# A change to a kernel

A Trainium2 kernel in raw Bass. Each change is traced through the code before it is run; then its result is given, and at the end why.

## The inputs

From the reference program:

~~~python
kernel_name = 'mk_flamingo_gated_d1_seqx_r8_b3f39c'
~~~

The reference program's inputs, by name, type and shape:

~~~text
x: float32 [16, 128, 256]
ctx_2048: float32 [16, 128, 256]
g_xattn: float32 [1]
g_ffn: float32 [1]
L0_xattn_ssm_kernel: float32 [16, 256]
L0_xattn_D: float32 [16]
L0_ffn_w_router: float32 [256, 32]
L0_ffn_corr_bias: float32 [32]
L0_ffn_gate_w: float32 [32, 256, 176]
L0_ffn_up_w: float32 [32, 256, 176]
L0_ffn_down_w: float32 [32, 176, 256]
L0_ffn_sh_gate_w: float32 [256, 352]
L0_ffn_sh_up_w: float32 [256, 352]
L0_ffn_sh_down_w: float32 [352, 256]
~~~

## The kernel

This version passes the check below. Parts that the changes do not touch are left out, as marked.

~~~python
import numpy as np
import concourse.bass as bass
from concourse import mybir
from contextlib import ExitStack
P = 128
B, HD, L = 16, 128, 256
NH, DH = 16, 8
BLK = L // P
GB = 4
NG = B // GB
HALF = NH // 2
NP = DH * (DH + 1) // 2
# ... lines 13 to 17 left out
M = 176
MH = M // 2
SHM = 2 * M
SHP = -(-SHM // P)
SHP_AT = [min(c * P, SHM - P) for c in range(SHP)]
T = B * HD
KC = L // P
# ... lines 25 to 33 left out
WGU_E = KC * 2 * M
# ... lines 35 to 37 left out
CTX_AT = EARLY * WGU_E
TOE_AT = CTX_AT + NG * BLK * HD * GB
XN_AT = TOE_AT + NH * L
PROD_AT = XN_AT + GB * L
PROD_H = BLK * HALF * NP * GB
CONV_AT = PROD_AT + 2 * PROD_H
CONV_H = HALF * BLK * NP * GB
PARTS = 4
assert BLK * GB * 2 * P <= CONV_H
Z_AT = CONV_AT + 2 * CONV_H
Z_SIZE = CELLS * DH * DH
TMP_AT = Z_AT + Z_SIZE
TMP_SIZE = 2432
WIDE_AT = TMP_AT + TMP_SIZE - 3 * P
WIDE_A_AT = WIDE_AT - 2 * P
# ... lines 53 to 61 stand in the diff
WD_MID = (TMP_AT - WD_AT) // WD_E // 2 * 2
WD_LAST = (X2T_AT - WD_AT) // WD_E // 2 * 2
assert WD_AT <= CONV_AT
WORK = 2048
NX = 4
NPICK = 24
YR = 16
XT_AT = 0
SG_AT = XT_AT + 2 * L
H_AT = SG_AT + 2 * M
HT_AT = H_AT + 2 * M
MASK_AT = HT_AT + 2 * L
TW_AT = MASK_AT + 2 * E
TE_AT = TW_AT + NPICK
assert TE_AT + NTILES <= WORK and NX <= GB
S = 3
# ... lines 78 to 83 left out
KNOWN = (NG - 1) * GB
# ... lines 85 to 90 left out
IN_RANGE = "the tile table is made on the chip with every value clamped to its range"
def build(nc, x, ctx_t, toeplitz, g_xattn, g_ffn, skip_d, w_router, corr_bias,
# ... lines 93 to 100 left out
    with ctx:
        def sb(name, shape, dt=fp32):
            return ctx.enter_context(nc.sbuf_tensor(name, shape, dt))
        def sem(name):
            return ctx.enter_context(nc.semaphore(name))
        arena_at = -(-nc.sbuf_base // 32) * 32
        arena = sb("arena", [P, ARENA])
# ... lines 108 to 111 left out
        shgu_sb = sb("shgu_sb", [P, KC, 2 * SHM])
        shd_sb = sb("shd_sb", [P, SHP, L])
# ... lines 114 to 118 left out
        ident = sb("ident", [P, P])
        bias_sb = sb("bias_sb", [P, E])
        skip_sb = sb("skip_sb", [P, NH])
        gates = sb("gates", [P, 2])
        before_b = sb("before_b", [P, P], bf16)
        ones_b = sb("ones_b", [P, P], bf16)
        mask_b = sb("mask_b", [P, NG, GB, E], bf16)
# ... lines 126 to 142 left out
        bank = [ctx.enter_context(nc.psum_tensor(f"bank{i}", [P, 512], fp32)) for i in range(8)]
        def win(t, at, dims, parts=P):
            return bass.AP(t, at, [[int(np.prod(t.shape[1:])), parts]] + [list(d) for d in dims])
        pay = [payload[:, :, :], payload_2[:, :, :]]
        router_sb = win(arena, ROUTER_AT, [[E, KC], [1, E]])
# ... lines 148 to 154 left out
        consts_done = sem("consts_done")
        iota_done = sem("iota_done")
        toe_done = sem("toe_done")
        tanh_done = sem("tanh_done")
        blank_done = sem("blank_done")
        blanks_stored = sem("blanks_stored")
        table_steps = sem("table_steps")
        norm_others_done = sem("norm_others_done")
        vstep = sem("vector_steps")
        norm_x_done, norm_done, xn_ready, qT_ready, q_ready = sem("norm_x_done"), sem("norm_done"), sem("xn_ready"), sem("qT_ready"), sem("q_ready")
        products_ready, conv_ready, conv_copied = sem("products_ready"), sem("conv_ready"), sem("conv_copied")
        pairs_summed, attn_ready = sem("pairs_summed"), sem("attn_ready")
        x2_ready, x2T_ready, x2T_copied = sem("x2_ready"), sem("x2T_ready"), sem("x2T_copied")
        logits_ready, scores_ready = sem("logits_ready"), sem("scores_ready")
        mask_ready, rank_ready, slots_ready = sem("mask_ready"), sem("rank_ready"), sem("slots_ready")
# ... lines 170 to 176 stand in the diff
        counts_ready, meta_ready, meta_spread, tables_ready = (
            sem("counts_ready"), sem("meta_ready"), sem("meta_spread"), sem("tables_ready"))
        meta_a_ready, meta_a_spread, tables_a_ready = sem("meta_a_ready"), sem("meta_a_spread"), sem("tables_a_ready")
        last_blank_stored = sem("last_blank_stored")
        early_in, last_in = sem("early_weights_in"), sem("last_weights_in")
        late_in = [sem(f"late_weights_in{i}") for i in range(2)]
        t_loaded = [sem(f"tile_loaded{i}") for i in range(NX)]
        t_xT, t_x, t_gu, t_silu, t_h = sem("t_xT"), sem("t_x"), sem("t_gu"), sem("t_silu"), sem("t_h")
        t_hT, t_hT_copied, t_y, t_y_copied = sem("t_hT"), sem("t_hT_copied"), sem("t_y"), sem("t_y_copied")
        t_masked, t_picked = sem("t_masked"), sem("t_picked")
        all_added = sem("all_added")
        t_added = [sem(f"tile_added{i}") for i in range(NX)]
        sums_in = [[sem(f"sum{i}_in{c}") for c in range(len(CHUNKS))] for i in range(S)]
        f_added, f_done = sem("final_added"), sem("final_done")
        out_stored = sem("out_stored")
# ... lines 192 to 199 left out
        def table_value(eng, table, at, high):
            return nc.values_load_multi_w_load_instructions(
                table[0:1, bass.ds(at, 1)], engines=[eng.engine], min_val=0, max_val=high,
# ... lines 203 to 206 left out
                return
            with eng.If(last <= n):
                ending(n)
            with eng.Else():
                next_block(n + 1)
                more_blocks(eng, last, n + 1, ending, next_block)
        tile_e = win(work, TE_AT, [[1, NTILES]])
        xT_half = lambda t, k: win(work, XT_AT + t % 2 * L + k * P, [[1, P]])
        hT_half = lambda t, c: win(work, HT_AT + t % 2 * L + c * P, [[1, P]], parts=MH)
        y_at = [(blank, 0)]
        y_at += [(b, i * L) for b, n in ((q_sb, 4), (shgu_sb, 5), (shd_sb, SHP), (shout, GB - 1)) for i in range(n)]
        y_row = lambda t: win(*y_at[t % YR], [[1, L]])
        pick_w = lambda t: win(work, TW_AT + t % NPICK, [[1, 1]])
        def shout_at(b):
# ... lines 221 to 226 stand in the diff
        def pairs(s, d):
            return win(arena, PROD_AT + s * PROD_H + PAIR_AT[d],
                       [[HALF * GB * NP, BLK], [NP, HALF * GB], [1, DH - d]])
        def load_up(eng, a, b, done):
            eng.dma_start(wgu[:, a * WGU_E:b * WGU_E].rearrange("p (e n) -> p e n", n=2 * WGU_E),
                          w_gu[a // 2:b // 2].rearrange("e p n -> p e n")).then_inc(done, 16)
        def load_down(eng, a, b, done):
            eng.dma_start(wd[:, a * WD_E:b * WD_E].rearrange("p (e n) -> p e n", n=2 * WD_E),
                          w_down[a // 2:b // 2].rearrange("e p n -> p e n")).then_inc(done, 16)
        GATES_IN, REST_IN = 16 * 2, 16 * 6
        def load_toe(eng, s):
            eng.dma_start(win(arena, TOE_AT + s * HALF * L, [[1, HALF * L]]),
                          toeplitz[:, s * HALF * L:(s + 1) * HALF * L]).then_inc(toe_in[s], 16)
        V_FIRST, V_LOOP = 28, 31
        @block.sync
        def _(sp):
# ... lines 243 to 247 left out
            sp.dma_start(win(arena, CTX_AT + CG, [[CG, NG - 1], [1, CG]]),
                         ctx_t[1:NG].rearrange("g p n -> p g n")).then_inc(rest_in, 16)
            sp.dma_start(bias_sb[:, :], corr_bias.partition_broadcast(P)).then_inc(rest_in, 16)
            sp.dma_start(router_sb[:, :, :], w_router.rearrange("(c p) e -> p c e", p=P)).then_inc(rest_in, 16)
            sp.dma_start(shgu_sb[:, :, 0:SHM], sh_gu[0].rearrange("(c p) m -> p c m", p=P)).then_inc(rest_in, 16)
            sp.dma_start(shgu_sb[:, :, SHM:2 * SHM], sh_gu[1].rearrange("(c p) m -> p c m", p=P)).then_inc(rest_in, 16)
            sp.dma_start(shd_sb[:, 0:SHP, :], sh_down.rearrange("(c p) n -> p c n", p=P)).then_inc(rest_in, 16)
# ... lines 255 to 264 left out
            def store_shared(g):
                for b in range(GB):
                    sp.wait_ge(sh_copied, g * GB + b + 1)
                    sp.dma_start(sums[0:T, :].rearrange("(p n) c -> p n c", n=B)[:, bass.ds(g * GB + b, 1), :],
                                 win(*shout_at(b), [[L, 1], [1, L]])).then_inc(sh_stored[b], 16)
            for g in range(NG - 2):
# ... lines 271 to 275 left out
            sp.wait_ge(conv_ready, NG * NH)
            for i, e in enumerate(range(EARLY, E, 2)):
                piece(i, load_up, e, e + 2)
            sp.wait_ge(attn_ready, 2 * NG)
            for i, e in enumerate(range(0, WD_MID, DOWN_PIECE)):
                piece(UP_PIECES + i, load_down, e, min(e + DOWN_PIECE, WD_MID))
            store_shared(NG - 2)
# ... lines 283 to 294 left out
            sp.wait_ge(payload_free, NG)
# ... lines 296 to 300 left out
            sp.wait_ge(payload_free, NG + 1)
# ... lines 302 to 313 left out
        def _(pool):
# ... lines 315 to 320 left out
            nc.gpsimd.memset(ident[:, :], 0.0)
            nc.gpsimd.memset(before_b[:, :], 0.0)
            link(nc.gpsimd.memset(ones_b[:, :], 1.0))
            nc.gpsimd.affine_select(out=ident[:, :], in_=ident[:, :], compare_op=ALU.not_equal, fill=1.0,
# ... lines 325 to 332 left out
            nc.gpsimd.tensor_scalar(list_b[:, :], iota_e[:, :], float(LIST // P), None, ALU.mult)
            link(nc.gpsimd.tensor_scalar(tile_at[:, :], iota_e[:, 0:T // P], float(P), None, ALU.mult))
            link(nc.gpsimd.tensor_scalar(tok_id[:, :], win(lane_dump, 0, [[0, B]]), float(B), None, ALU.mult))
            for p in pay:
                nc.gpsimd.memset(p[:, :, SCORE_END:ROW], 0.0)
            link(nc.gpsimd.tensor_tensor(tok_id[:, :], tok_id[:, :], iota_e[:, 0:B], ALU.add))
            nc.gpsimd.memset(blank[:, :], 0.0).then_inc(consts_done, 1)
            pool.wait_ge(consts_done, 1)
            nc.gpsimd.tensor_copy(blank[:, TOK_AT:TOK_AT + 1], dump[:, :]).then_inc(blank_done, 1)
            pool.wait_ge(blanks_stored, 48)
            pool.sem_inc(payload_free, 1)
            for g in range(NG):
                pool.wait_ge(slots_ready, g + 1)
                pool.sem_inc(held, 1)
                for b in range(GB):
                    for k in range(TOPK):
                        sent = (g * GB + b) * TOPK + k
                        if sent >= AHEAD:
# ... lines 351 to 357 stand in the diff
                            lists, bass.IndirectOffsetOnAxis(ap=slots[:, g % 2, b, k:k + 1], axis=0),
                            pay[g % 2][:, b, :], None).then_inc(scattered[sent % AHEAD], 16)
                for landed in scattered:
                    pool.wait_ge(landed, (g + 1) * (GB * TOPK // AHEAD * 16))
                pool.sem_inc(payload_free, 1)
            def add_tile(t):
                pool.wait_ge(t_y_copied, t + 1)
                pool.wait_ge(t_picked, t + 1)
                if t >= S:
                    pool.wait_ge(t_added[(t - S) % NX], nth(t - S))
                pool.sem_inc(held, 1)
                nc.gpsimd.indirect_dma_start(
                    sums, bass.IndirectOffsetOnAxis(ap=dest[:, t % NPICK:t % NPICK + 1], axis=0),
                    y_row(t), None, compute_op=ALU.add).then_inc(t_added[t % NX], 16)
# ... lines 372 to 380 left out
            for stored in sh_stored:
                pool.wait_ge(stored, 16 * (NG - 1))
# ... lines 383 to 389 left out
        def _(act):
            act.dma_start(skip_sb[:, :], skip_d.partition_broadcast(P)).then_inc(skip_in, 16)
            act.dma_start(gates[:, 0:1], g_xattn.partition_broadcast(P)).then_inc(gates_in, 16)
            act.dma_start(gates[:, 1:2], g_ffn.partition_broadcast(P)).then_inc(gates_in, 16)
            load_toe(act, 0)
            act.wait_ge(rows_in, 16)
            load_toe(act, 1)
            act.wait_ge(iota_done, 6)
            act.wait_ge(skip_in, 16)
            def scale_identity(s):
                for h in range(s * HALF, (s + 1) * HALF):
                    last = nc.scalar.activation(win(work, h * P, [[1, P]]), ident[:, :], ACT.Identity,
                                                scale=skip_sb[:, h:h + 1])
                last.then_inc(skip_done, 1)
            scale_identity(0)
            def group(g, attend, route):
                def empty_conv(heads):
                    for h in heads:
# ... lines 408 to 424 stand in the diff
                    else:
                        act.wait_ge(norm_x_done, 1)
                    for b in range(GB):
                        scale, bias = (norm_x[:, i, bass.ds((g + 1) * GB + b, 1)] for i in range(2))
                        last = nc.scalar.activation(win(arena, XN_AT + b * L, [[1, L]]), rows[:, bass.ds((g + 1) * GB + b, 1), :],
                                                    ACT.Identity, bias=bias, scale=scale)
                        if b % 2:
                            last.then_inc(xn_ready, 1)
                    if not route:
                        scale_identity(1)
                    for p in range(2):
                        act.wait_ge(qT_ready, (g + 1) * 2 + p + 1)
                        for b in range(2):
                            last = nc.scalar.copy(
                                win(q_sb, (2 * p + b) * DH, [[DH * GB, BLK], [BLK * DH * GB, NH], [1, DH]]),
# ... lines 440 to 447 stand in the diff
                    copy_shared(g - 1, GB - 1)
                if route:
                    act.wait_ge(norm_done, g + 1)
                    act.wait_ge(payload_free, max(1, g))
                    act.sem_inc(held, 1)
                    for b in range(GB):
                        last = nc.scalar.activation(pay[g % 2][:, b, 0:L], rows[:, bass.ds(g * GB + b, 1), :],
                                                    ACT.Identity, bias=norm[:, 1, b:b + 1], scale=norm[:, 0, b:b + 1])
                        if b % 2:
                            last.then_inc(x2_ready, 1)
                    for p in range(2):
                        act.wait_ge(x2T_ready, g * 2 + p + 1)
                        nc.scalar.copy(win(arena, X2T_AT + p * 512, [[1, 512]]), bank[p][:, :]).then_inc(x2T_copied, 1)
                    if attend:
                        empty_conv(range(HALF + 2, HALF + 4))
                    nc.scalar.activation(spare[:, :], lane[:, :], ACT.Sigmoid)
                    act.wait_ge(logits_ready, g + 1)
                    nc.scalar.activation(pay[g % 2][:, :, SCORE_AT:SCORE_END], win(bank[4], 0, [[E, GB], [1, E]]),
                                         ACT.Sigmoid).then_inc(scores_ready, 1)
                    silu(0)
# ... lines 468 to 479 stand in the diff
            nc.scalar.activation(gates[:, :], gates[:, :], ACT.Tanh).then_inc(tanh_done, 1)
            for g in range(NG - 1):
                group(g, True, True)
            group(NG - 1, False, True)
            act.wait_ge(tables_ready, 1)
            for stored in sh_stored:
                act.wait_ge(stored, 16 * (NG - 1))
            load_down(act, WD_MID, WD_LAST, last_in)
            act.wait_ge(sh_added, GB)
            load_down(act, WD_LAST, E, last_in)
            def silu(t):
                act.wait_ge(t_gu, t + 1)
                if t >= 2:
                    act.wait_ge(t_h, t - 1)
                nc.scalar.activation(win(work, SG_AT + t % 2 * M, [[1, M]]), bank[2 + t % 2][:, 0:M],
                                     ACT.Silu).then_inc(t_silu, 1)
            def copy_hT(t):
# ... lines 497 to 499 left out
                nc.scalar.copy(win(work, HT_AT + t % 2 * L, [[1, L]], parts=MH),
# ... lines 501 to 508 left out
            def tile_step(t):
                silu(t)
# ... lines 511 to 531 left out
        def _(dve):
            count = [0]
            def group(g, attend, route, start):
# ... lines 535 to 541 left out
                def layernorms(row, n, r, done):
# ... lines 543 to 550 left out
                    link(nc.vector.tensor_scalar(y.bitcast(i32), v.bitcast(i32), -0.5, float(0x5F3759DF),
                                                 ALU.mult, ALU.add))
                    for i in range(3):
                        link(nc.vector.tensor_tensor(z, y, y, ALU.mult))
                        link(nc.vector.scalar_tensor_tensor(z, z, -0.5, v, ALU.mult, ALU.mult))
                        link(nc.vector.scalar_tensor_tensor(r[:, 0, :] if i == 2 else y, z, 1.5, y, ALU.add, ALU.mult))
                    nc.vector.scalar_tensor_tensor(r[:, 1, :], moments[:, 0:n, 0], -1.0, r[:, 0, :],
                                                   ALU.mult, ALU.mult).then_inc(done, 1)
                def products():
                    for s in range(2):
                        for d in range(DH):
                            last = nc.vector.tensor_tensor(pairs(s, d), context(g + 1, s, 0, DH - d),
                                                           context(g + 1, s, d, DH - d), ALU.mult)
                        last.then_inc(products_ready, 1)
                        if not route:
# ... lines 566 to 570 left out
                def times_q(s, between=None):
# ... lines 572 to 575 left out
                    for d in range(DH):
                        y = win(arena, CONV_AT + s * CONV_H + PAIR_AT[d], [[NP, CELLS], [1, DH - d]])
                        if d == 3 and between:
                            between()
                        ways = ((0, d * DH + d), (d, (DH - d) % DH * DH)) if d else ((0, 0),)
                        for i0, z0 in ways:
                            last = nc.vector.tensor_tensor(
                                win(arena, Z_AT + z0, [[DH * DH, CELLS], [1, DH - d]]), y,
                                win(q_sb, q_at + i0, [[DH, CELLS], [1, DH - d]]), ALU.mult)
                    link(last)
                cell = DH * DH
                def sum_to_parts(s, pair):
                    low, high = (win(arena, Z_AT + o + pair * 2 * DH,
                                     [[BLK * GB * cell, HALF], [cell, BLK * GB], [DH, 2], [1, DH]])
                                 for o in (0, PARTS * DH))
                    return nc.vector.tensor_tensor(
                        win(*part_at(2 * pair, s * HALF * DH), [[DH, HALF], [2 * P, BLK * GB], [P, 2], [1, DH]]),
                        low, high, ALU.add)
# ... lines 594 to 609 stand in the diff
                    nc.vector.tensor_copy(pay[g % 2][:, :, TOK_AT], tok_id[:, bass.ds(g * GB, GB)])
                    at = [TMP_AT]
                    def tmp(*shape):
                        n = int(np.prod(shape))
                        o = at[0]
                        at[0] += n
                        return o
                    def flat(o, n, step=1):
                        return win(arena, o, [[step, n]])
                    scores = pay[g % 2][:, :, SCORE_AT:SCORE_END]
                    sfc = tmp(GB, E)
                    link(nc.vector.tensor_tensor(win(arena, sfc, [[E, GB], [1, E]]), scores,
                                                 win(bias_sb, 0, [[0, GB], [1, E]]), ALU.add))
                    NP2 = GB * E // 2
                    hi2, lo2 = tmp(NP2), tmp(NP2)
# ... lines 625 to 646 left out
                    link(nc.vector.tensor_scalar(flat(flag, G4), flat(marked, G4), MARKED, MARK, ALU.is_ge, ALU.mult))
# ... lines 648 to 653 left out
                    return tmp, at
                def place_rows(tmp, at):
# ... lines 656 to 658 left out
                    if g == NG - 2:
                        nc.vector.tensor_copy(count_a[:, :], bank[4][:, 2 * GB * E:(2 * GB + 1) * E])
                    link(nc.vector.scalar_tensor_tensor(win(arena, place, [[E, GB], [1, E]]),
                                                        win(bank[4], GB * E, [[E, GB], [1, E]]), 1.0,
                                                        mask_b[:, g, :, :], ALU.add, ALU.mult))
# ... lines 664 to 666 left out
                    assert at[0] <= KNOWN_AT
                    nc.vector.tensor_scalar(slots[:, g % 2, :, 0:TOPK], win(arena, slot_f, [[8, GB], [1, TOPK]]), -1.0,
                                            None, ALU.add).then_inc(slots_ready, 1)
                if not route:
                    layernorms(0, GB, norm_x[:, :, 0:GB], norm_x_done)
                    dve.wait_ge(ctx_in, 16)
                if attend:
                    products()
                if route:
                    for p in range(2):
                        dve.wait_ge(attn_ready, g * 2 + p + 1)
                        r = rows[:, bass.ds(g * GB + 2 * p, 2), :].rearrange("p b l -> p (b l)")
                        last = nc.vector.scalar_tensor_tensor(r, bank[p][:, :], gates[:, 0:1], r, ALU.mult, ALU.add)
                    link(last, hold=True)
                    layernorms(g * GB, GB, norm, norm_done)
                    if not attend:
                        describe_known(link)
                else:
                    dve.wait_ge(others_in, 16)
                    dve.wait_ge(norm_x_done, 1)
                    layernorms(GB, B - GB, norm_x[:, :, GB:B], norm_others_done)
                if attend:
                    times_q(0)
                    if not route:
                        dve.wait_ge(toe_done, 2)
                    sum_to_parts(0, 0)
                    if not route:
                        sum_rest(0)
                if route:
                    chosen = choose()
                    shared_times(0)
                    if attend:
                        sum_rest(0)
# ... lines 700 to 717 stand in the diff
                    if route:
# ... lines 719 to 726 stand in the diff
                def tmp(n):
                    at[0] += n
                    return at[0] - n
                def flat(o, n=1):
                    return win(arena, o, [[1, n]])
                PAD, FULL = E // 2, KNOWN * HD // P
                cmp = tmp(EA * FULL)
                run = [tmp(PAD + E), tmp(PAD + E)]
                upto = tmp(1 + E)
                past, pn, ex, first, off, high, meta = tmp(E), tmp(E), tmp(1), tmp(1), tmp(1), tmp(1), tmp(2)
                assert at[0] <= WIDE_A_AT
                nc.vector.memset(flat(run[0], PAD + E), 0.0)
                nc.vector.memset(flat(run[1], PAD), 0.0)
                nc.vector.memset(flat(upto), 0.0)
# ... lines 741 to 752 left out
                link(nc.vector.tensor_tensor(flat(pn, E), flat(past, E), taken_a[:, :], ALU.mult))
# ... lines 754 to 757 left out
                nc.vector.tensor_scalar(flat(high), flat(ex), -float(LIST), float(E * LIST), ALU.mult, ALU.add)
                link(nc.vector.tensor_scalar(flat(off), lane[:, :], flat(first), float(P), ALU.subtract, ALU.mult))
                link(nc.vector.tensor_tensor(flat(off), flat(off), flat(high), ALU.min))
                link(nc.vector.scalar_tensor_tensor(flat(meta), flat(ex), float(LIST), flat(off), ALU.mult, ALU.add))
# ... lines 762 to 769 left out
            def describe_tiles(between):
# ... lines 771 to 775 left out
                at = [TMP_AT]
                def tmp(n):
                    at[0] += n
                    return at[0] - n
# ... lines 780 to 788 left out
                chain(nc.vector.tensor_tensor(win(arena, cmp, [[T // P, E], [1, T // P]]), win(arena, cnt, [[1, E], [0, T // P]]),
                                              win(tile_at, 0, [[0, E], [1, T // P]]), ALU.is_gt))
                chain(nc.vector.tensor_reduce(flat(nt, E), win(arena, cmp, [[T // P, E], [1, T // P]]), AX, ALU.add))
                chain(nc.vector.tensor_tensor(flat(nt, E), flat(nt, E), taken_a[:, :], ALU.subtract))
                chain(nc.vector.tensor_copy(flat(run[0] + PAD, E), flat(nt, E)))
                s, src = 1, 0
                while s < E:
                    chain(nc.vector.tensor_tensor(flat(run[1 - src] + PAD, E), flat(run[src] + PAD, E),
                                                  flat(run[src] + PAD - s, E), ALU.add))
                    s, src = 2 * s, 1 - src
                nc.vector.tensor_scalar(tile_code[:, NTILES:NTILES + 1], flat(run[src] + PAD + E - 1), -float(BEYOND), None,
                                        ALU.add)
                past, pn, full, ex, first, n_e, last_e, skip, a_e = (
                    tmp(E), tmp(E), tmp(E), tmp(1), tmp(1), tmp(1), tmp(1), tmp(E), tmp(1))
# ... lines 803 to 809 stand in the diff
                chain(nc.vector.tensor_reduce(flat(last_e), flat(past, E), AX, ALU.max))
                chain(nc.vector.tensor_scalar(flat(past, E), iota_e[:, :], flat(ex), None, ALU.is_equal))
                nc.vector.tensor_tensor(flat(skip, E), flat(past, E), taken_a[:, :], ALU.mult)
                chain(nc.vector.tensor_tensor(flat(pn, E), flat(past, E), flat(cnt, E), ALU.mult))
# ... lines 814 to 819 stand in the diff
                chain(nc.vector.tensor_tensor(flat(start), flat(off), flat(top), ALU.min))
                chain(nc.vector.scalar_tensor_tensor(flat(meta), flat(ex), float(LIST), flat(start), ALU.mult, ALU.add))
                chain(nc.vector.tensor_tensor(flat(meta + 1), flat(ex), flat(last_e), ALU.min))
                chain(nc.vector.tensor_tensor(flat(meta + 2), flat(off), flat(start), ALU.subtract))
                assert at[0] <= WIDE_AT
                nc.vector.tensor_copy(win(arena, WIDE_AT, [[P, 3], [1, P]]), win(arena, meta, [[1, 3], [0, P]])).then_inc(meta_ready, 1)
            def spread_tables():
                dve.wait_ge(meta_spread, 1)
                nc.vector.tensor_copy(tile_row[:, NA:NTILES], bank[1][:, 0:P])
                nc.vector.tensor_copy(tile_code[:, NA:NTILES], bank[1][:, P:2 * P])
                nc.vector.tensor_copy(tile_e[:, NA:NTILES], bank[1][:, P:2 * P])
                nc.vector.tensor_scalar(tile_dump[:, NA:NTILES], bank[1][:, 2 * P:3 * P], lane[:, 0:1], dump[:, 0:1],
                                        ALU.is_gt, ALU.mult).then_inc(tables_ready, 1)
            dve.wait_ge(rows_in, 16)
# ... lines 834 to 838 left out
            for g in range(NG - 1):
                steps = group(g, True, True, g * V_LOOP + V_FIRST)
                assert steps == V_LOOP, steps
            group(NG - 1, False, True, V_FIRST + (NG - 1) * V_LOOP)
            dve.wait_ge(tables_ready, 1)
            dve.wait_ge(sh_added, GB)
# ... lines 845 to 849 left out
            def pick(t):
                dve.wait_ge(t_loaded[t % NX], nth(t))
                mask = win(work, MASK_AT + t % 2 * E, [[1, E]])
                nc.vector.scalar_tensor_tensor(mask, iota_e[:, :], tile_e[:, t:t + 1], payload[:, t % NX, SCORE_AT:SCORE_END],
                                               ALU.is_equal, ALU.mult).then_inc(t_masked, 1)
# ... lines 855 to 860 left out
            def times(t):
# ... lines 862 to 864 left out
                nc.vector.tensor_tensor(win(work, H_AT + t % 2 * M, [[1, M]]), win(work, SG_AT + t % 2 * M, [[1, M]]),
                                        bank[2 + t % 2][:, M:2 * M], ALU.mult).then_inc(t_h, 1)
# ... lines 867 to 878 left out
            for i in range(S - 1):
                for c, (lo, hi) in enumerate(CHUNKS):
# ... lines 881 to 884 left out
                    nc.vector.scalar_tensor_tensor(r, win(arena, (i * B + lo) * L, [[1, (hi - lo) * L]]), gates[:, 1:2], r,
                                                   ALU.mult, ALU.add).then_inc(f_added, 1)
            for c, (lo, hi) in enumerate(CHUNKS):
# ... lines 888 to 890 left out
                nc.vector.scalar_tensor_tensor(end, end, gates[:, 1:2], rows[:, lo:hi, :].rearrange("p b l -> p (b l)"),
                                               ALU.mult, ALU.add).then_inc(f_done, 1)
        @block.tensor
        def _(pe):
# ... lines 895 to 897 left out
            x2T = lambda b, k: win(arena, X2T_AT + (b * KC + k) * P, [[1, P]])
            CB = NP * GB
            def group(g, attend, route):
                def convolve(s, heads):
                    pe.wait_ge(products_ready, (g + 1) * 2 + s + 1)
                    if not route:
# ... lines 904 to 912 left out
                def attention():
                    pe.wait_ge(pairs_summed, g * 2 + 2)
                    for p in range(2):
                        for b in range(2):
                            for k in range(BLK):
                                for r in range(PARTS):
                                    tensor, at = part_at(r, (k * GB + 2 * p + b) * 2 * P)
                                    last = nc.tensor.matmul(bank[p][:, (b * BLK + k) * P:(b * BLK + k + 1) * P],
                                                            win(tensor, at, [[1, P]]), ident[:, :], is_transpose=True,
                                                            start=(r == 0), stop=(r == PARTS - 1))
                        last.then_inc(attn_ready, 1)
                def transpose_rows(source, made, count, to, ready):
                    for p in range(2):
                        pe.wait_ge(made, count(p))
                        for b in range(2):
                            for k in range(KC):
# ... lines 929 to 971 stand in the diff
                    shared_down(g - 1, GB - 1)
                if attend and route:
                    convolve(1, range(2, 3))
                if route:
                    transpose_rows(lambda b, k: pay[g % 2][:, b, k * P:(k + 1) * P],
                                   x2_ready, lambda p: g * 2 + p + 1, 0, x2T_ready)
                    if attend:
                        convolve(1, range(3, 4))
                    pe.wait_ge(x2T_copied, g * 2 + 2)
                    for b in range(GB):
                        for k in range(KC):
                            last = nc.tensor.matmul(bank[4][:, b * E:(b + 1) * E], x2T(b, k), router_sb[:, k, :],
                                                    start=(k == 0), stop=(k == KC - 1))
                    last.then_inc(logits_ready, 1)
                    if attend:
                        pe.wait_ge(q_ready, (g + 1) * 2 + 2)
                    else:
                        pe.wait_ge(meta_a_ready, 1)
                        for c in range(2):
                            last = nc.tensor.matmul(bank[1][:, c * NA:(c + 1) * NA], win(arena, WIDE_A_AT + c * P, [[1, P]]),
                                                    ident[:, 0:NA], start=True, stop=True)
                        last.then_inc(meta_a_spread, 1)
                    shared_up(0)
                if attend and route:
                    convolve(1, range(HALF // 2, HALF))
                elif attend:
# ... lines 998 to 1004 stand in the diff
                    for seen in range(g * GB):
                        nc.tensor.matmul(rank(0), ones_b[:, :], each_b(mask_b, seen * E, GB), start=False, stop=False)
                    pe.wait_ge(mask_ready, g + 1)
                    for b in range(GB - 1):
                        nc.tensor.matmul(rank(b + 1), ones_b[:, :], each_b(mask_b, (g * GB + b) * E, GB - 1 - b),
                                         start=False, stop=False)
                    last = nc.tensor.matmul(rank(0), before_b[:, :], win(mask_b, g * GB * E, [[1, GB * E]]),
                                            start=False, stop=True)
                    if g == NG - 2:
                        for seen in range(KNOWN):
                            last = nc.tensor.matmul(bank[4][:, 2 * GB * E:(2 * GB + 1) * E], ones_b[:, :],
                                                    win(mask_b, seen * E, [[1, E]]), start=(seen == 0),
                                                    stop=(seen == KNOWN - 1))
                    last.then_inc(rank_ready, 1)
                    if not attend:
                        for seen in range(B):
# ... lines 1021 to 1043 stand in the diff
            for g in range(NG - 1):
                group(g, True, True)
            group(NG - 1, False, True)
            pe.wait_ge(tables_ready, 1)
            def xT(t):
                pe.wait_ge(t_loaded[t % NX], nth(t))
                if t >= 2:
                    pe.wait_ge(t_x, t - 1)
                for k in range(KC):
                    last = nc.tensor.transpose(bank[t % 2][:, k * P:(k + 1) * P],
                                               payload[:, t % NX, k * P:(k + 1) * P], ident[:, :])
                last.then_inc(t_xT, 1)
            def gate_up(t, e):
                if t == NA:
                    pe.wait_ge(last_in, 32)
# ... lines 1059 to 1061 left out
                for k in range(KC):
                    last = nc.tensor.matmul(bank[2 + t % 2][:, 0:2 * M], xT_half(t, k),
                                            wgu[:, bass.ds(e * WGU_E + k * 2 * M, 2 * M)],
                                            start=(k == 0), stop=(k == KC - 1))
                last.then_inc(t_gu, 1)
            def hT(t):
# ... lines 1068 to 1070 left out
                for c in range(2):
                    last = nc.tensor.transpose(bank[4 + t % 2][0:MH, c * P:(c + 1) * P],
                                               win(work, H_AT + t % 2 * M + c * MH, [[1, MH]]), ident[:, :])
# ... lines 1074 to 1108 left out
def toeplitz_layout(kern):
    kern = np.asarray(kern)
    padded = np.concatenate([np.zeros((NH, P), kern.dtype), kern], axis=1)
    at = P + np.arange(L)[None, :] - np.arange(P)[:, None]
    return np.ascontiguousarray(padded[:, at].transpose(1, 0, 2)).reshape(P, NH * L)
def shared_down_layout(down):
    down = np.asarray(down)
    whole = (SHP - 1) * P
    again = np.zeros((SHP * P - SHM, L), down.dtype)
    return np.concatenate([down[:whole], again, down[whole:]])
def kernel(x, ctx_2048, g_xattn, g_ffn, L0_xattn_ssm_kernel, L0_xattn_D, L0_ffn_w_router,
# ... lines 1120 to 1123 left out
    c = np.asarray(ctx_2048).reshape(NG, GB, NH, DH, BLK, P).transpose(0, 5, 4, 2, 1, 3)
    gu = np.stack([np.asarray(L0_ffn_gate_w), np.asarray(L0_ffn_up_w)], axis=2)
    gu = gu.reshape(E // 2, 2, KC, P, 2 * M).transpose(0, 3, 1, 2, 4)
    dn = np.asarray(L0_ffn_down_w).reshape(E // 2, 2, 2, MH, L).transpose(0, 3, 1, 2, 4)
    arrays = {
        "x": np.asarray(x),
        "ctx_t": c.reshape(NG, P, BLK * HD * GB),
# ... lines 1131 to 1145 left out
~~~

## The check

Each version is built for the chip and then run in the instruction-level simulator with its race detector on. The run must end, and the outputs must be finite and agree with the reference within bounds. A version can fail by a data race, a semaphore race, a deadlock, NaN or inf, wrong values, a read of memory that it has not written, or a refusal by the build. The simulator fills memory that was never written with NaN and refuses most reads of bytes that still belong to an earlier tile.

## Change 1, to the kernel above

~~~diff
--- before.py
+++ after.py
@@ -53,9 +53,8 @@
 KNOWN_AT = TMP_AT + 1024
 X2T_AT = TMP_AT + TMP_SIZE
 SILU_AT = X2T_AT + GB * L
-HS_AT = SILU_AT + SHM
-HST_AT = HS_AT + SHM
-SHOUT_AT = HST_AT + 4 * P
+HST_AT = SILU_AT
+SHOUT_AT = HST_AT + SHP * GB * P
 ROUTER_AT = SHOUT_AT + L
 assert ROUTER_AT + KC * E <= ARENA
 STATS_AT, MOMENTS_AT, NEWTON_AT = TMP_AT, TMP_AT + 6 * B, TMP_AT + 8 * B
@@ -170,7 +169,7 @@
         scattered = [sem(f"scattered{i}") for i in range(AHEAD)]
         payload_free = sem("payload_free")
         gate_ready, silu_ready, sh_h_ready = sem("gate_ready"), sem("silu_ready"), sem("sh_h_ready")
-        sh_hT_ready, sh_hT_copied = sem("sh_hT_ready"), sem("sh_hT_copied")
+        up_ready = sem("up_ready")
         sh_ready, sh_copied = sem("sh_ready"), sem("sh_copied")
         sh_stored = [sem(f"sh_stored{b}") for b in range(GB)]
         sh_added = sem("sh_added")
@@ -221,6 +220,11 @@
             return (shout, b * L) if b < GB - 1 else (arena, SHOUT_AT)
         def part_at(r, at):
             return (work, r * P + at) if r < 2 else (arena, CONV_AT + (r - 2) * P + at)
+        GATE_BANK, UP_BANK, DOWN_BANK = (5, 7, 5), 6, (4, 7)
+        def sh_hT(c, b=0, n=GB):
+            return win(arena, HST_AT + (c * GB + b) * P, [[1, n * P]])
+        def sh_out(b):
+            return bank[DOWN_BANK[b % 2]][:, 0:L]
         def context(g, s, i, n):
             return win(arena, CTX_AT + g * BLK * HD * GB + s * HALF * DH * GB + i,
                        [[HD * GB, BLK], [DH, HALF * GB], [1, n]])
@@ -351,7 +355,7 @@
                             pool.wait_ge(scattered[sent % AHEAD], sent // AHEAD * 16)
                         nth_of = b * TOPK + k
                         if g == NG - 1 and 0 < nth_of < GB * TOPK // 2:
-                            pool.wait_ge(sh_h_ready, g * GB + 1 + nth_of // 3)
+                            pool.wait_ge(sh_h_ready, g * SHP + 1 + nth_of // 4)
                         elif g == NG - 1 and nth_of:
                             pool.wait_ge(t_xT, 1 + (nth_of - GB * TOPK // 2) // 2)
                         nc.gpsimd.indirect_dma_start(
@@ -408,17 +412,14 @@
                         act.wait_ge(conv_ready, (g + 1) * NH + h + 1)
                         nc.scalar.copy(win(arena, CONV_AT + h * BLK * NP * GB, [[1, BLK * NP * GB]]),
                                        bank[2 + h % 2][:, 0:BLK * NP * GB]).then_inc(conv_copied, 1)
-                def silu(b):
-                    act.wait_ge(gate_ready, g * GB + b + 1)
-                    nc.scalar.activation(win(arena, SILU_AT, [[1, SHM]]), bank[5][:, 0:SHM], ACT.Silu).then_inc(silu_ready, 1)
-                def copy_sh_hT(g, b):
-                    act.wait_ge(sh_hT_ready, g * GB + b + 1)
-                    nc.scalar.copy(win(arena, HST_AT, [[1, SHP * P]]), bank[7][:, 0:SHP * P]).then_inc(sh_hT_copied, 1)
+                def silu(c):
+                    act.wait_ge(gate_ready, g * SHP + c + 1)
+                    nc.scalar.activation(sh_hT(c), bank[GATE_BANK[c]][:, :], ACT.Silu).then_inc(silu_ready, 1)
                 def copy_shared(g, b):
                     if g:
                         act.wait_ge(sh_stored[b], 16 * g)
                     act.wait_ge(sh_ready, g * GB + b + 1)
-                    nc.scalar.copy(win(*shout_at(b), [[1, L]]), bank[4][:, 0:L]).then_inc(sh_copied, 1)
+                    nc.scalar.copy(win(*shout_at(b), [[1, L]]), sh_out(b)).then_inc(sh_copied, 1)
                 if attend:
                     if route:
                         act.wait_ge(norm_others_done, 1)
@@ -440,8 +441,6 @@
                                 win(bank[5 + p], b * L, [[P, BLK], [DH, NH], [1, DH]]))
                         last.then_inc(q_ready, 1)
                     empty_conv(range(HALF))
-                if route and g:
-                    copy_sh_hT(g - 1, GB - 1)
                 if attend and route:
                     empty_conv(range(HALF, HALF + 2))
                 if route and g:
@@ -468,12 +467,10 @@
                 if attend:
                     empty_conv(range(HALF + 4 if route else HALF, NH))
                 if route:
-                    for b in range(GB):
-                        if b < GB - 1 or not attend:
-                            copy_sh_hT(g, b)
-                        if b + 1 < GB:
-                            silu(b + 1)
-                        if b < GB - 1 and attend:
+                    for c in range(1, SHP):
+                        silu(c)
+                    if attend:
+                        for b in range(GB - 1):
                             copy_shared(g, b)
             group(-1, True, False)
             act.wait_ge(gates_in, GATES_IN)
@@ -594,16 +591,14 @@
                 def sum_rest(s):
                     sum_to_parts(s, 1).then_inc(pairs_summed, 1)
                     dve.wait_ge(pairs_summed, (g + 1) * 2 + s + 1)
-                def shared_times(b):
-                    dve.wait_ge(silu_ready, g * GB + b + 1)
-                    if b:
-                        dve.wait_ge(sh_hT_ready, g * GB + b)
-                    nc.vector.tensor_tensor(win(arena, HS_AT, [[1, SHM]]), win(arena, SILU_AT, [[1, SHM]]),
-                                            bank[6][:, 0:SHM], ALU.mult).then_inc(sh_h_ready, 1)
+                def shared_times(c):
+                    dve.wait_ge(silu_ready, g * SHP + c + 1)
+                    dve.wait_ge(up_ready, g * SHP + c + 1)
+                    nc.vector.tensor_tensor(sh_hT(c), sh_hT(c), bank[UP_BANK][:, :], ALU.mult).then_inc(sh_h_ready, 1)
                 def add_shared(b):
                     dve.wait_ge(sh_ready, g * GB + b + 1)
                     r = rows[:, g * GB + b, :]
-                    nc.vector.scalar_tensor_tensor(r, bank[4][:, 0:L], gates[:, 1:2], r, ALU.mult,
+                    nc.vector.scalar_tensor_tensor(r, sh_out(b), gates[:, 1:2], r, ALU.mult,
                                                    ALU.add).then_inc(sh_added, 1)
                 def choose():
                     dve.wait_ge(scores_ready, g + 1)
@@ -700,18 +695,10 @@
                     if not attend:
                         spread_known()
                     place_rows(*chosen)
-                    if not attend:
-                        shared_times(1)
                 if route and not attend:
-                    add_shared(0)
-                    def meanwhile():
-                        shared_times(2)
-                        add_shared(1)
-                    describe_tiles(meanwhile)
+                    describe_tiles(lambda c: shared_times(c))
                     spread_tables()
-                    for b in range(2, GB):
-                        if b == 3:
-                            shared_times(3)
+                    for b in range(GB):
                         add_shared(b)
                 if attend:
                     times_q(1, (lambda: shared_times(1)) if route else None)
@@ -719,8 +706,6 @@
                         shared_times(2)
                     sum_to_parts(1, 0)
                     sum_rest(1)
-                    if route:
-                        shared_times(3)
                 return count[0]
             def describe_known(link):
                 at = [KNOWN_AT]
@@ -803,7 +788,7 @@
                 chain(nc.vector.tensor_scalar(flat(full, E), flat(nt, E), 0.0, None, ALU.is_gt))
                 chain(nc.vector.tensor_scalar(flat(past, E), flat(run[src] + PAD, E), lane[:, 0:1], None, ALU.is_le))
                 chain(nc.vector.tensor_tensor(flat(pn, E), flat(past, E), flat(nt, E), ALU.mult))
-                between()
+                between(1)
                 nc.vector.tensor_reduce(flat(ex), flat(past, E), AX, ALU.add)
                 chain(nc.vector.tensor_reduce(flat(first), flat(pn, E), AX, ALU.add))
                 chain(nc.vector.tensor_tensor(flat(past, E), flat(full, E), iota_e[:, :], ALU.mult))
@@ -814,6 +799,7 @@
                 nc.vector.tensor_reduce(flat(a_e), flat(skip, E), AX, ALU.add)
                 chain(nc.vector.tensor_reduce(flat(n_e), flat(pn, E), AX, ALU.add))
                 chain(nc.vector.tensor_tensor(flat(first), flat(first), flat(a_e), ALU.subtract))
+                between(2)
                 off, top, start, meta = tmp(1), tmp(1), tmp(1), tmp(3)
                 chain(nc.vector.tensor_scalar(flat(off), lane[:, :], flat(first), float(P), ALU.subtract, ALU.mult))
                 chain(nc.vector.tensor_scalar(flat(top), flat(n_e), -float(P), 0.0, ALU.add, ALU.max))
@@ -929,43 +915,35 @@
                                 last = nc.tensor.transpose(bank[to + p][:, (b * KC + k) * P:(b * KC + k + 1) * P],
                                                            source(2 * p + b, k), ident[:, :])
                         last.then_inc(ready, 1)
-                def shared_up(b):
-                    if b:
-                        pe.wait_ge(sh_h_ready, g * GB + b)
-                    for half in range(2):
+                def shared_up(c):
+                    for half, to in ((0, GATE_BANK[c]), (1, UP_BANK)):
+                        if c and half:
+                            pe.wait_ge(sh_h_ready, g * SHP + c)
                         for k in range(KC):
-                            last = nc.tensor.matmul(bank[5 + half][:, 0:SHM], x2T(b, k),
-                                                    shgu_sb[:, k, half * SHM:(half + 1) * SHM],
+                            at = half * SHM + SHP_AT[c]
+                            last = nc.tensor.matmul(bank[to][:, :], shgu_sb[:, k, at:at + P],
+                                                    win(arena, X2T_AT + k * P, [[KC * P, GB], [1, P]]),
                                                     start=(k == 0), stop=(k == KC - 1))
-                    last.then_inc(gate_ready, 1)
-                def shared_hT(g, b):
-                    pe.wait_ge(sh_h_ready, g * GB + b + 1)
-                    if b:
-                        pe.wait_ge(sh_hT_copied, g * GB + b)
+                        last.then_inc(up_ready if half else gate_ready, 1)
+                def shared_down(g, b):
+                    if b >= 2:
+                        if g == NG - 1:
+                            pe.wait_ge(sh_added, b - 1)
+                        else:
+                            pe.wait_ge(sh_copied, g * GB + b - 1)
                     for c in range(SHP):
-                        last = nc.tensor.transpose(bank[7][:, c * P:(c + 1) * P],
-                                                   win(arena, HS_AT + SHP_AT[c], [[1, P]]), ident[:, :])
-                    last.then_inc(sh_hT_ready, 1)
-                def shared_down(g, b):
-                    pe.wait_ge(sh_hT_copied, g * GB + b + 1)
-                    if b and g == NG - 1:
-                        pe.wait_ge(sh_added, b)
-                    elif b:
-                        pe.wait_ge(sh_copied, g * GB + b)
-                    for c in range(SHP):
-                        last = nc.tensor.matmul(bank[4][:, 0:L], win(arena, HST_AT + c * P, [[1, P]]),
-                                                shd_sb[:, c, :], start=(c == 0), stop=(c == SHP - 1))
+                        pe.wait_ge(sh_h_ready, g * SHP + c + 1)
+                        last = nc.tensor.matmul(sh_out(b), sh_hT(c, b, 1), shd_sb[:, c, :],
+                                                start=(c == 0), stop=(c == SHP - 1))
                     last.then_inc(sh_ready, 1)
                 if route:
                     attention()
                 if attend:
                     if route and g:
-                        pe.wait_ge(sh_h_ready, g * GB)
+                        pe.wait_ge(sh_h_ready, g * SHP)
                     transpose_rows(lambda b, k: win(arena, XN_AT + b * L + k * P, [[1, P]]),
                                    xn_ready, lambda p: (g + 1) * 2 + p + 1, 5, qT_ready)
                     convolve(0, range(HALF))
-                if route and g:
-                    shared_hT(g - 1, GB - 1)
                 if attend and route:
                     convolve(1, range(0, 2))
                 if route and g:
@@ -998,7 +976,7 @@
                     convolve(1, range(HALF))
                 if route:
                     if not attend:
-                        shared_hT(g, 0)
+                        pe.wait_ge(scores_ready, g + 1)
                     rank = lambda b: bank[4][:, (GB + b) * E:2 * GB * E]
                     each_b = lambda t, at, n: win(t, at, [[0, n], [1, E]])
                     nc.tensor.matmul(rank(0), ones_b[:, :], each_b(list_b, 0, GB), start=True, stop=False)
@@ -1021,23 +999,18 @@
                             last = nc.tensor.matmul(bank[0][:, 0:E], ones_b[:, :], win(mask_b, seen * E, [[1, E]]),
                                                     start=(seen == 0), stop=(seen == B - 1))
                         last.then_inc(counts_ready, 1)
-                    if attend:
-                        shared_hT(g, 0)
                     shared_up(1)
+                    shared_up(2)
                     pe.wait_ge(slots_ready, g + 1)
                     for b in range(GB - 1 if attend else GB):
                         shared_down(g, b)
-                        if b + 2 == GB and not attend:
+                        if b == 0 and not attend:
                             pe.wait_ge(meta_ready, 1)
                             pe.wait_ge(tables_a_ready, 1)
                             for c in range(3):
                                 last = nc.tensor.matmul(bank[1][:, c * P:(c + 1) * P], win(arena, WIDE_AT + c * P, [[1, P]]),
                                                         ident[:, :], start=True, stop=True)
                             last.then_inc(meta_spread, 1)
-                        if b + 1 < (GB - 1 if attend else GB):
-                            shared_hT(g, b + 1)
-                        if b + 2 < GB:
-                            shared_up(b + 2)
             pe.wait_ge(iota_done, 6)
             group(-1, True, False)
             pe.wait_ge(rest_in, REST_IN)
~~~

### Trace

1. Hunks in order.
- Layout: `HS_AT` goes, `HST_AT = SILU_AT`, `SHOUT_AT = HST_AT + SHP * GB * P`; `ROUTER_AT` moves.
- Semaphores: `sh_hT_ready`, `sh_hT_copied` go; `up_ready` comes.
- New names: `GATE_BANK = (5, 7, 5)`, `UP_BANK = 6`, `DOWN_BANK = (4, 7)`, `sh_hT`, `sh_out`.
- Pool: the last group waits on `sh_h_ready >= g * SHP + 1 + nth_of // 4`.
- ScalarE: `silu(c)` writes `sh_hT(c)`; `copy_sh_hT` and its calls go; `copy_shared` reads `sh_out(b)`; the tail runs `silu(1)`, `silu(2)`, then the copies.
- VectorE: `shared_times(c)` works in place; `add_shared` reads `sh_out(b)`; last-group order changes; `shared_times(3)` goes; `between(1)`, `between(2)`.
- TensorE: `shared_up(c)` swaps operands; `shared_hT` goes; `shared_down` has new waits; the wait before the qT transposes becomes `g * SHP`; a `scores_ready` wait replaces `shared_hT(g, 0)`; `shared_up(2)` moves up; the meta spread moves to `b == 0`.

2. Space. SHM = 352, SHP = 3, `SHP_AT = [0, 128, 224]`, GB = 4, NG = 4. The old span from `SILU_AT` to `SHOUT_AT` was 352 + 352 + 512 = 1216 floats; the new one is 1536. `ARENA`, `E` and `WD_AT` are left out, so the assert on `ROUTER_AT` cannot be evaluated.

3. Shapes and values. `shared_up` takes a 128×128 stationary slice of `shgu_sb` (last column 352 + 224 + 128 = 704) and a moving operand `[[256, 4], [1, 128]]`, 512 columns, one full bank. This matches `x2T(b, k)` at `(b * KC + k) * P`. The output is [m, (b, token)], and `sh_hT(c, b, 1)` at `(c * 4 + b) * 128` picks batch b. Chunk 2 covers m 224..351; `shared_down_layout` puts 32 zero rows before `down[256:]`, so the overlap adds nothing. `shared_times` has one PSUM input. All operands are legal.

4. Counts. `gate_ready`, `up_ready`, `silu_ready`, `sh_h_ready` each rise 3 per routed group: `shared_times` runs at 0, 1 (inside `times_q`), 2, or through `between` for g = 3. The final value is 12. The pool wait asks 10 + `nth_of // 4`; `TOPK` is left out, and the wait is reachable up to `nth_of` = 11.

5. Bank 5. `shared_up(0)` follows `pe.wait_ge(q_ready, (g + 1) * 2 + 2)`. Does `shared_up(2)` overwrite the gate while `silu(0)` reads it? `shared_up(1)` waits for `sh_h_ready >= 3g + 1`, which follows `silu_ready >= 3g + 1`; closed. The qT transposes into banks 5 and 6 wait for `sh_h_ready >= 3g`, the last `shared_times(2)`, which follows `silu(2)`. For g = 3, `attention()` waits on `pairs_summed >= 8`, raised on VectorE after `shared_times(2)` of group 2.

6. Bank 6. Each up half with c > 0 waits for `sh_h_ready >= 3g + c`, the read of chunk c − 1. The reader waits on `up_ready`. Ordered both ways.

7. Bank 7. `shared_up(1)` of group g+1 overwrites what `copy_shared(g, 1)` and `copy_shared(g, 3)` read. ScalarE runs `copy_shared(g, 3)` before the `x2_ready` activations, and TensorE waits on `x2_ready` earlier than `shared_up(1)`. `shared_down(g, 1)` waits for `sh_h_ready >= 3g + 2`, after `silu(1)` read the bank. `shared_down(g - 1, 3)` waits for `sh_copied >= 4(g - 1) + 2`, the copy of b = 1. No gap remains.

8. Bank 4, routed and attending groups. `shared_down(g, 0)` follows `slots_ready >= g + 1`, after `place_rows` read the ranks. `shared_down(g, 2)` waits for `sh_copied >= 4g + 1`. The next logits follow `x2T_copied`, raised after `copy_shared(g, 2)` on ScalarE.

9. Removed waits before `rank`. The `rank(0)` matmul writes bank 4 with `start=True` while ScalarE's sigmoid may read the logits there. The Trainium skill, "PSUM — Partial Sum Buffer", states that two engines on one bank and quadrant collide even at disjoint columns. For g = 3 the new `scores_ready >= 4` wait replaces the order that `shared_hT(g, 0)` gave. For attending groups the removed `shared_hT(g, 0)` stood after the ranks. Before them runs `convolve(1, range(4, 8))`, heads 12..15, two banks alternating; ScalarE empties head 12 only after the sigmoid. The waits of `convolve` after the one on `products_ready` are left out, and these lines are unchanged.

10. `sh_hT` reuse. `silu(0)` of group g+1 overwrites chunk 0, read last by `shared_down(g, 3)`. That matmul precedes `shared_up(0)` of g+1, whose increment `silu` waits on. The Trainium skill, "TensorE: Matmul & The Clock Gate", states that matmuls complete in program order. ScalarE also waited on `sh_ready` for that group. In-place multiply has identical input and output windows.

11. Cycle test, attending group. TensorE: ranks need `mask_ready`; `shared_up(1)` needs `shared_times(0)`, which VectorE runs after `choose`; `shared_up(2)` needs `shared_times(1)`, before `slots_ready` is waited on. VectorE: `place_rows` needs only `rank_ready`; `times_q(1)` needs convolutions copied before `silu(1)`; `shared_times(1)` needs `silu(1)` and `up_ready`, both reachable. `shared_times(2)` then releases `shared_down`. `shared_down(g, 2)` needs `copy_shared(g, 0)`, which needs `sh_stored[0] >= 16g`, a store of the previous group. Nothing circles.

12. Cycle test, g = 3. `between(1)` needs `shared_up(1)`, issued after `counts_ready`. `between(2)` needs `shared_up(2)`, waiting on `sh_h_ready >= 11`, raised by `between(1)`. `shared_down(3, 0)` needs 12, raised by `between(2)` before `meta_ready`. The spread then frees `spread_tables`. `shared_down(3, 1)` has no further wait; b = 2 waits for `sh_added >= 1`, b = 3 for 2, matching readers of banks 4 and 7. ScalarE runs `silu(1)`, `silu(2)` before `tables_ready`.

13. Late weights. `load_down(act, WD_LAST, E, last_in)` follows `sh_added >= 4`, after all four `shared_down`, so `sh_hT` is free. Could it reach `SHOUT_AT` or the router? The shift only moves both higher, and the `sh_stored` waits stay. TensorE's tile loop now waits only on `tables_ready`, yet follows `shared_down(3, 3)` on its queue, hence `sh_added >= 2`. `hT(0)` writes bank 4 after `t_h`, raised on VectorE after `add_shared(3)`. Lines for the tile output banks are left out; those matmuls depend on `hT`.

14. Same-engine hazard: `between` calls sit between `chain` links and touch no `tmp` window. The counted `link` steps are unchanged, so `V_LOOP` = 31 holds.

15. Weighing. No fault shows in the printed lines. The riskiest new access is the gate write into bank 7 by `shared_up(1)`, closed by `pe.wait_ge(made, count(p))` on `x2_ready`. The open item is the 320-float growth against the unseen `ARENA`. The version should pass.

Verdict before the run: it passes the check (chance of passing: 70 in 100).

### Result

The version passed the check.

## Why change 1 passed

A near version failed with a data race:

~~~text
PsumBankConflict: PSUM bank conflict (core 0): Activation READ(bank4) and the earlier PE WRITE(bank4) both use PSUM bank 4, partitions 0-31, and nothing orders them: the earlier instruction is PE instruction #476 and engine Activation is only synchronized with PE instructions through #463.
Prior Instruction I-8566 :  PE Matmult out=[dt.float32@bank4_set+128:[[512, 128], [1, 128]]] in=[dt.bfloat16@mask_b_set+160:[[512, 128], [0, 4], [1, 32]], dt.bfloat16@ones_b_set:[[128, 128], [1, 128]]] start_tensor_calc=False stop_tensor_calc=False tile_size=(128, 128) tile_position=(0, 0) 
[cut]
~~~

From that version to this one:

~~~diff
--- before.py
+++ after.py
@@ -976,4 +976,6 @@
                     convolve(1, range(HALF))
                 if route:
+                    if not attend:
+                        pe.wait_ge(scores_ready, g + 1)
                     rank = lambda b: bank[4][:, (GB + b) * E:2 * GB * E]
                     each_b = lambda t, at, n: win(t, at, [[0, n], [1, E]])
~~~

The weak place is PSUM bank 4 in the last group (`not attend`). ScalarE's sigmoid reads the logits in columns 0..127 of `bank[4]`, while the `rank(0)` matmuls write columns 128..255. The Trainium skill, "PSUM — Partial Sum Buffer", states that two engines on one bank and quadrant collide even at disjoint columns; the message applies the same rule.

In the original kernel `shared_hT(g, 0)` stood before the ranks and waited on `sh_h_ready`, which `shared_times(0)` raises after `choose()` has waited on `scores_ready`. The change removes that call, and `pe.wait_ge(scores_ready, g + 1)` takes over: the sigmoid itself raises `scores_ready`, so no rank matmul starts before the read ends.

The near version lacks only that wait. I-8566 writes `bank4_set+128` over 128 columns from `mask_b_set+160` with `[0, 4], [1, 32]`. That gives E = 32 and `seen` = 5 in `for seen in range(g * GB)`, a `rank(0)` matmul. The Activation read is the sigmoid: its wait on `logits_ready` covers PE work only through the last logits matmul, which is #463. After that matmul the last group issues 2 `meta_a` matmuls, 4 in `shared_up(0)`, 1 from `list_b` and 6 for `seen` = 0..5. That is 13 in all and ends at #476.

Attending groups run `convolve(1, range(HALF // 2, HALF))` before the ranks; its waits after the one on `products_ready` are not printed. No run on the chip is shown.

The trace in hindsight. Step 9 decided it, tying the new `scores_ready` wait to the removed `shared_hT(g, 0)`. Step 15 nevertheless ranked bank 7 riskiest; the near version failed on bank 4.

Step 7 is false in "`shared_down(g, 1)` waits for `sh_h_ready >= 3g + 2`": that wait comes only at c = 1, and the wait in front of its first write to bank 7 is for 3g + 1. The cover is earlier on the TensorE queue: the 3g + 2 wait in `shared_up(2)` and the 3g + 3 wait in `shared_down(g, 0)`. Step 13 is also inexact in "now waits only on `tables_ready`": the change does not touch that line, and `xT` waits on `t_loaded` as well.

Left-out lines carried step 9 (the waits of `convolve`) and step 13 (the waits of `hT`, `WD_AT`). The pass settles, for the simulator, those orders, the 320-float growth against `ARENA` from step 2, and the pool wait of step 4.

To carry over. When a change deletes a TensorE helper, list the waits it carried and check every later matmul on that queue whose PSUM bank another engine may still be reading, disjoint columns included. Check the last or first group separately, since its branch skips the work that orders the other groups.
